# A change to a kernel

A Trainium2 kernel in raw Bass. Each change is traced through the code before it is run; then its result is given, and at the end why.

## The inputs

The reference program's inputs, by name, type and shape:

~~~text
L0_attn_hidden_states: float32 [1, 1024, 256]
L0_attn_q_proj_w: float32 [3072, 256]
L0_attn_kv_a_proj_w: float32 [128, 256]
L0_attn_kv_a_ln_w: float32 [64]
L0_attn_kv_b_proj_w: float32 [4096, 64]
L0_attn_o_proj_w: float32 [256, 2048]
L0_ffn_router_weight: float32 [64, 256]
L0_ffn_gate_up_proj: float32 [64, 256, 192]
L0_ffn_down_proj: float32 [64, 96, 256]
L1_attn_w_f: float32 [256, 256]
L1_attn_w_i: float32 [256, 256]
L1_attn_w_v: float32 [256, 256]
L1_attn_w_q: float32 [256, 256]
L1_attn_w_ro: float32 [256, 256]
L1_attn_w_aux: float32 [256, 256]
L1_attn_w_up: float32 [256, 256]
L1_attn_w_gate: float32 [256, 256]
L1_attn_w_down: float32 [256, 256]
L1_attn_init_state: float32 [256]
L1_ffn_router_w: float32 [256, 8]
L1_ffn_w1: float32 [8, 256, 1024]
L1_ffn_w2: float32 [8, 512, 256]
L1_ffn_w_gate: float32 [256, 1024]
L1_ffn_w_up: float32 [256, 1024]
L1_ffn_w_down: float32 [1024, 256]
~~~

## The kernel

This version passes the check below. Parts that the changes do not touch are left out, as marked.

~~~python
import concourse.bass as bass
from concourse import mybir
from contextlib import ExitStack
P = 128
T, HID = 1024, 256
TILES = T // P
HC = HID // P
HEADS, NOPE, ROPE, VDIM, RANK = 16, 128, 64, 128, 64
QDIM = NOPE + ROPE
PAIRS = HEADS // 2
LN_EPS, RMS_EPS = 1e-5, 1e-6
BANK = 512
MASKED = -1e30
E0, TOP0, CAP, I0 = 64, 8, 128, 96
SLOTS = E0 * CAP
ROW = HID + 2 * TOP0
E1, TOP1, I1, SH = 8, 2, 512, 1024
# ... lines 18 to 23 left out
BLOCKS = T * TOP1 // P + E1 - 1
# ... lines 25 to 27 left out
def build(nc, x, xT, wq, wq_ropeT, wkv_aT, kv_ln, wkv_b, woT, router0T, gate_up0, down0, w_in, init_state,
# ... lines 29 to 33 left out
    with ctx:
        def sb(name, shape, dt=f32):
            return ctx.enter_context(nc.sbuf_tensor(name, shape, dt))
        def sem(name):
            return ctx.enter_context(nc.semaphore(name))
# ... lines 39 to 58 left out
        ident = sb("ident", [P, P])
# ... lines 60 to 91 left out
        pT_hi = [xT_hi[:, 0, 0:BANK], xT_hi[:, 0, BANK:], xT_lo[:, 1, 0:BANK]]
        pT_lo = [xT_lo[:, 0, 0:BANK], xT_lo[:, 0, BANK:], xT_lo[:, 1, BANK:]]
# ... lines 94 to 96 left out
        sgd = sb("sgd", [P, 2, BANK])
# ... lines 98 to 104 left out
        x1 = x1_rows[:, :, 0:HID]
        homes, top_f = x1_rows[:, :, HID:HID + TOP0], x1_rows[:, :, HID + TOP0:]
# ... lines 107 to 109 left out
        earlier = sb("earlier", [P, P], bf16)
        ones_bf = sb("ones_bf", [P, P], bf16)
        iota_e = sb("iota_e", [P, E0])
        spare = cutB4(TILES, TOP0)
# ... lines 114 to 116 left out
        top_v = cutB4(TILES, TOP0)
        top_i = sb("top_i", [P, TILES, TOP0], u32)
# ... lines 119 to 121 left out
        onehot = wkb.rearrange("p h r -> p (h r)")[:, 0:TOP0 * E0].rearrange("p (a b) -> p a b", a=TOP0)
        placed = wkb.rearrange("p h r -> p (h r)")[:, TOP0 * E0:].rearrange("p (a b) -> p a b", a=TOP0)
        place8 = cutB4(TILES, TOP0)
        valid = sb("valid", [P, TILES, TOP0])
        slot = cutB4(TILES, TOP0)
        slot_t = sb("slot_t", [P, TOP0])
        RING = 8
        send_i = sb("send_i", [P, TILES, TOP0], i32)
        home_i = sb("home_i", [P, RING], i32)
        weight = sb("weight", [P, TILES, TOP0])
# ... lines 132 to 140 left out
        mine = area3[:, 7168 + E0:7168 + E0 + 4 * TOP0].rearrange("p (a e k) -> p a e k", a=2, e=2)
        home = area3[:, 7168 + 2 * E0:7168 + 2 * E0 + 2]
        gathered = cutC2(2, TOP0, HID)
# ... lines 144 to 155 left out
        x3T = cutD3(HC, T)
        SC = SH // P
# ... lines 158 to 162 left out
        hs = cutD3(SC, BANK)
# ... lines 164 to 166 left out
        hd, hdT = cutE3(BANK), cutE3(2, BANK)
        yd = hs[:, SC - 1, :].rearrange("p (u n) -> p u n", u=2)
        router1_s = sb("router1_s", [P, HC, E1])
        iota_b = sb("iota_b", [P, BLOCKS])
        iota_r = sb("iota_r", [P, TILES])
        lg1 = sb("lg1", [P, TILES, E1])
        tv1 = sb("tv1", [P, TILES, E1])
# ... lines 174 to 180 stand in the diff
        nblk = sb("nblk", [P, E1])
        ones_e = sb("ones_e", [P, E1])
        blk_end = sb("blk_end", [P, E1])
        blk_start = sb("blk_start", [P, E1])
        own_cmp = sb("own_cmp", [P, BLOCKS, E1])
        owner = sb("owner", [P, BLOCKS])
        owner_i = sb("owner_i", [P, BLOCKS], i32)
# ... lines 188 to 193 left out
        xe_d = nc.dram_tensor("xe_d", (SLOTS + T * TOP0, ROW), f32).ap()
        ye_d = nc.dram_tensor("ye_d", (SLOTS + T * TOP0, HID), f32).ap()
        banks = [ctx.enter_context(nc.psum_tensor(f"scores{u}", [P, 2 * BANK], f32)) for u in range(2)]
        pT = [ctx.enter_context(nc.psum_tensor(f"probsT_ps{u}", [P, BANK], f32)) for u in range(2)]
        misc = ctx.enter_context(nc.psum_tensor("misc_ps", [P, BANK], f32))
        acc = ctx.enter_context(nc.psum_tensor("acc_ps", [P, BANK], f32))
        ctx_ps = misc
        def out_of(n):
            return (half[3] if n > LAST_TWO and n % 2 else acc)[:, 0:HID]
        half = [banks[u][:, b * BANK:(b + 1) * BANK] for u in range(2) for b in range(2)]
        ld_x, ld_xT, ld_kv = (sem(n) for n in ("ld_x", "ld_xT", "ld_kv"))
        ld_head = [sem(f"ld_head{u}") for u in range(2)]
        consts, made = sem("consts"), sem("made")
        x_split, kv_ready, sq_done, keys_done, kT_ps, k_split, lat_split = (
            sem(n) for n in ("x_split", "kv_ready", "sq_done", "keys_done", "kT_ps", "k_split", "lat_split"))
        weff_ps, weff_f32, weff_split, wvo_ps, wvo_done, qT_ps, qT_done = (
            sem(n) for n in ("weff_ps", "weff_f32", "weff_split", "wvo_ps", "wvo_done", "qT_ps", "qT_done"))
        q_half, q_split, scores_ready, max_ready, probs_ready = (
            sem(n) for n in ("q_half", "q_split", "scores_ready", "max_ready", "probs_ready"))
        pT_ps, hi_done, lo_done, ctx_step, ctx_copied, rinv_done, out_ready, out_read = (
            sem(n) for n in ("pT_ps", "hi_done", "lo_done", "ctx_step", "ctx_copied", "rinv_done", "out_ready",
                             "out_read"))
        dve_w, dve_ln = sem("dve_w"), sem("dve_ln")
        dve_step, var_done, rstd_done, x1_done, stored = (
            sem(n) for n in ("dve_step", "var_done", "rstd_done", "x1_done", "stored"))
        block = ctx.enter_context(nc.Block())
        rows_zeroed, homes_made, home_step, home_done = (
            sem(n) for n in ("rows_zeroed", "homes_made", "home_step", "home_done"))
        zeroed, x1T_psd, x1T_done, logits_done, logits_read, chosen_done, place_done, place_read, send_done = (
            sem(n) for n in ("zeroed", "x1T_psd", "x1T_done", "logits_done", "logits_read", "chosen_done",
                             "place_done", "place_read", "send_done"))
        sent = [sem(f"sent0_{u}") for u in range(2)]
        consts0, route_step, exp0, weight_done = (
            sem(n) for n in ("consts0", "route_step", "exp0", "weight_done"))
        ld_gu = [sem(f"ld_gu{u}") for u in range(RING // 2)]
        ld_dn = [sem(f"ld_dn{u}") for u in range(RING // 2)]
        ld_xe = [sem(f"ld_xe{u}") for u in range(RING // 2)]
        moved = [sem(f"moved{u}") for u in range(RING)]
        xeT_ps, xeT_done, gu_ready, silu_done, h_done, ye_ps, ye_done = (
            sem(n) for n in ("xeT_ps", "xeT_done", "gu_ready", "silu_done", "h_done", "ye_ps", "ye_done"))
        (ld_wc, combined, comb_step, x2_done, x2T_psd, x2T_done, fi_ready, vq_ready,
         ug_ready, gates_done, mid_step, z_done, r_done, lu_done, mix_ready, mix_read, x3_done) = (
            sem(n) for n in ("ld_wc", "combined", "comb_step", "x2_done", "x2T_psd",
                             "x2T_done", "fi_ready", "vq_ready", "ug_ready", "gates_done", "mid_step", "z_done",
                             "r_done", "lu_done", "mix_ready", "mix_read", "x3_done"))
        gath = [sem(f"gath{u}") for u in range(2)]
        (ld_w1, ld_w2, ld_sh, ld_router1, x3T_ps, x3T_done, lg1_ready, d_step, ch1_done, pl1_ready, slots1_ready,
         sent1, tanh1, consts1, gs_ready, gs_silu, hs_done, sh_ready, sh_read, last_go) = (
            sem(n) for n in ("ld_w1", "ld_w2", "ld_sh", "ld_router1", "x3T_ps", "x3T_done", "lg1_ready", "d_step",
                             "ch1_done", "pl1_ready", "slots1_ready", "sent1", "tanh1", "consts1", "gs_ready",
                             "gs_silu", "hs_done", "sh_ready", "sh_read", "last_go"))
        ld_xd = [sem(f"ld_xd{u}") for u in range(2)]
        st_yd = [sem(f"st_yd{u}") for u in range(2)]
        (xdT_ps, xdT_half, xdT_done, w1_half, w1_split, w1_used, sgd_done, hd_done, hdT_ps, hdT_done, yd_ps, yd_done,
         final_step, result_done) = (
            sem(n) for n in ("xdT_ps", "xdT_half", "xdT_done", "w1_half", "w1_split", "w1_used", "sgd_done", "hd_done", "hdT_ps", "hdT_done", "yd_ps",
                             "yd_done", "final_step", "result_done"))
        st_out = [sem(f"st_out{u}") for u in range(2)]
        rec_ps = [[half[0], half[1], half[2]], [half[3], pT[0], pT[1]]]
        passed = sem("passed")
        root_done = sem("root_done")
        shw_half, shw_split, x3T_half, x3T_split = (sem(n) for n in ("shw_half", "shw_split", "x3T_half", "x3T_split"))
        x1_flat = x1_rows[:].rearrange("p t n -> p (t n)")
        def chain(eng, signal, base=0):
            count = [0]
            def link(ins):
                count[0] += 1
                ins.then_inc(signal, 1)
                eng.wait_ge(signal, base + count[0])
            return link
# ... lines 264 to 282 left out
        def w1_chunk(eng, i):
            e = eng.value_load(owner_i[0:1, bass.ds(i, 1)], min_val=0, max_val=E1 - 1)
# ... lines 285 to 288 left out
        def hold(eng, signal, value):
            eng.wait_ge(signal, value)
            eng.sem_inc(passed, 1)
# ... lines 292 to 321 left out
        def seat_of(what, n):
            return (pT + half[0:3])[seats[seat(what, n)]]
# ... lines 324 to 326 left out
        def row_of(n):
            if n < SHORT:
                return prob_rows[n % 20 // 2][:, n % 2 * BANK:(n % 2 + 1) * BANK]
# ... lines 330 to 336 left out
        def score_bank(n):
            if n < SHORT:
                return half[n % 4]
# ... lines 340 to 355 left out
        def _(sp):
# ... lines 357 to 412 left out
            sp.dma_start(init2[:], init_state).then_inc(ld_router1, 16)
            sp.dma_start(router1_s[:], router1.rearrange("(c p) e -> p c e", p=P)).then_inc(ld_router1, 16)
# ... lines 415 to 419 left out
            for u in range(2):
                sp.wait_ge(sent[u], 16 * TILES * TOP0 // 2)
# ... lines 422 to 427 left out
            homes_v = ye_d[SLOTS:, :].rearrange("(t p k) n -> t p (k n)", p=P, k=TOP0)
            def load_results(t):
                sp.dma_start(gathered[:, t % 2], homes_v[t].rearrange("p (k n) -> p k n", k=TOP0)).then_inc(gath[t % 2], 16)
            for u in range(RING):
                sp.wait_ge(moved[u], 16 * E0 // RING)
# ... lines 433 to 436 left out
            for t in range(TILES):
# ... lines 438 to 440 left out
                if t + 2 < E1:
                    load_w1(t + 2)
                if t >= TILES - 3:
                    dst, src = loads_sh[t - TILES + 3]
                    sp.dma_start(dst, src).then_inc(ld_sh, 16)
            sp.wait_ge(x3_done, TILES)
            for e in range(E1):
# ... lines 448 to 463 left out
        def _(pool):
            pool.memset(ident[:], 0.0).then_inc(made, 1)
# ... lines 466 to 468 left out
            pool.affine_select(out=ident[:], in_=ident[:], compare_op=ALU.not_equal, fill=1.0, base=0,
# ... lines 470 to 473 left out
            pool.tensor_copy(ident_bf[:], ident[:]).then_inc(consts, 1)
            pool.memset(zero_rows[:], 0.0).then_inc(consts0, 1)
            pool.memset(ones_bf[:], 1.0).then_inc(made, 1)
            pool.memset(earlier[:], 1.0).then_inc(made, 1)
            pool.memset(chosen_before[:, 0, :], 0.0).then_inc(made, 1)
            pool.wait_ge(made, 8)
            pool.affine_select(out=earlier[:], in_=earlier[:], compare_op=ALU.is_gt, fill=0.0, base=0,
# ... lines 481 to 483 left out
            pool.iota(spare, pattern=[[P, TILES], [T, TOP0]], base=SLOTS, channel_multiplier=1,
                      allow_small_or_imprecise_dtypes=True).then_inc(consts0, 1)
            pool.iota(iota_b[:], pattern=[[1, BLOCKS]], base=0, channel_multiplier=0,
                      allow_small_or_imprecise_dtypes=True).then_inc(consts1, 1)
            pool.iota(iota_r[:], pattern=[[P, TILES]], base=0, channel_multiplier=0,
                      allow_small_or_imprecise_dtypes=True).then_inc(consts1, 1)
            pool.memset(ones_e[:], 1.0).then_inc(consts1, 1)
            pool.memset(last_eps[:], LN_EPS).then_inc(consts1, 1)
            pool.iota(homes, pattern=[[P * TOP0, TILES], [1, TOP0]], base=SLOTS, channel_multiplier=TOP0,
                      allow_small_or_imprecise_dtypes=True).then_inc(homes_made, 1)
# ... lines 494 to 499 stand in the diff
                qt, h = divmod(2 * m, HEADS)
                two = qT[:, h * T:(h + 2) * T].rearrange("p (h t) -> p h t", h=2)[:, :, qt * P:(qt + 1) * P]
                if m >= 3:
                    pool.wait_ge(scores_ready, 2 * (m - 3) + 2)
                pool.tensor_copy(q_his[m % 3], two).then_inc(q_half, 1)
                pool.wait_ge(q_half, m + 1)
                pool.tensor_tensor(q_los[m % 3], two, q_his[m % 3].bitcast(f32), ALU.subtract).then_inc(q_split, 1)
# ... lines 507 to 509 left out
            def send(t, k):
                pool.wait_ge(send_done, t + 1)
                pool.indirect_dma_start(xe_d, bass.IndirectOffsetOnAxis(send_i[:, t, k:k + 1], 0),
                                        x1_rows[:, t, :], None).then_inc(sent[k % 2], 16)
# ... lines 514 to 518 left out
            def pool_slot(G, i, n):
# ... lines 520 to 522 left out
                if t == 0 and at == 0:
                    pool.wait_ge(homes_made, 2)
                    pool.wait_ge(rows_zeroed, 16 * ROWS_ZEROED)
                if 0 <= t < TILES - 1 and (t < TILES - 2 and at % 2 or t == TILES - 2 and at < TOP0):
                    send(t, at // 2 if t < TILES - 2 else at)
                if SETS + 2 <= G < GROUPS and (G % SETS, i) == (2, 0):
                    rstd_of(tile_of(G) - 1)
            head_slots(pool_slot)
            rstd_of(TILES - 1)
            for k in range(TOP0):
                send(TILES - 1, k)
            def send_home(e, u):
                hold(pool, ye_done, e + 1)
                hold(pool, home_done, e + 2 - u % 2)
                pool.indirect_dma_start(ye_d, bass.IndirectOffsetOnAxis(home_i[:, u:u + 1], 0),
                                        ye[:, u, :], None).then_inc(moved[u], 16)
            pool.wait_ge(zeroed, 16 * ZEROINGS)
            for e in range(RING):
                send_home(e, e)
            with pool.Fori(1, E0 // RING) as i:
                for u in range(RING):
                    send_home(RING * i + u, u)
# ... lines 545 to 553 left out
            for t in range(TILES):
                for k in range(TOP1):
                    pool.indirect_dma_start(xd_d, bass.IndirectOffsetOnAxis(slot1[:, t, k:k + 1], 0),
                                            x1[:, t, :], None).then_inc(sent1, 16)
            pool.wait_ge(st_yd[0], 16 * (BLOCKS - BLOCKS // 2))
            pool.wait_ge(st_yd[1], 16 * (BLOCKS // 2))
            for t in range(TILES):
                for k in range(TOP1):
                    pool.indirect_dma_start(last_rows[:, t, k, :], None, yd_d,
                                            bass.IndirectOffsetOnAxis(slot1[:, t, k:k + 1], 0)).then_inc(moved[t], 16)
# ... lines 564 to 566 left out
        def _(act):
# ... lines 568 to 570 left out
            def weff_copy(h, u):
                act.wait_ge(weff_ps, h + 1)
                act.copy(weff[:, u, :, 0:RANK],
# ... lines 574 to 604 left out
            def copy_ctx(G):
# ... lines 606 to 608 left out
                act.copy(ctxT[:, G % 2, :], ctx_ps[:]).then_inc(ctx_copied, 1)
            def copy_x1T(t):
# ... lines 611 to 613 left out
                act.copy(x1T[:], seat_of("rows", t)[:, 0:HID].rearrange("p (c n) -> p c n", c=HC)).then_inc(x1T_done, 1)
# ... lines 615 to 630 left out
            def expert_act(e, u):
                b = u % 2
                act.wait_ge(gu_ready, e + 1)
                act.activation(sg[:, b, :], half[b][0:I0, 0:P], ACT.Silu).then_inc(silu_done, 1)
            def expert_out(e, u):
                act.wait_ge(ye_ps, e + 1)
                if past(e, RING):
                    act.wait_ge(moved[u], turn(e, u) - 16)
                act.copy(ye[:, u, :], half[2 + u % 2][:, 0:HID]).then_inc(ye_done, 1)
# ... lines 640 to 651 left out
            def copy_x2T(t, u):
                act.wait_ge(x2T_psd, t + 1)
                act.copy(x2T[:, u], x1T_ps_c).then_inc(x2T_done, 1)
# ... lines 655 to 669 left out
                act.wait_ge(ug_ready, t + 1)
                act.activation(lgate[:, u], of(c[:, n:]), ACT.Silu).then_inc(gates_done, 1)
                read_out(t, u)
            def read_out(t, u):
                act.wait_ge(z_done, t + 1)
                if past(t, 2):
                    act.wait_ge(mix_ready, t - 1)
                act.activation(readout[:, u], zq[:, u], ACT.Silu, scale=0.5).then_inc(r_done, 1)
# ... lines 678 to 700 stand in the diff
                for n in range(b * SC, (b + 1) * SC):
                    act.wait_ge(gs_ready, n + 1)
                    if n >= 2:
                        act.wait_ge(hs_done, n - 1)
                    act.activation(sgd[:, n % 2, :], half[n % 2], ACT.Silu).then_inc(gs_silu, 1)
                    if n + 2 < (b + 1) * SC:
                        round_weights(n + 2)
            shared_act(0)
            def block_act(i, u):
# ... lines 710 to 712 left out
                act.activation(sgd[:, u, :], half[2 * u], ACT.Silu).then_inc(sgd_done, 1)
            def block_T(i, u):
# ... lines 715 to 717 left out
                act.copy(xdT_hi[:, u], x1T_ps_c).then_inc(xdT_half, 1)
            def round_w1(i, chunks, js):
                for j in js:
                    if past(i, 1):
                        act.wait_ge(w1_used, CHUNKS * (i - 1) + j + 1)
                    act.copy(w1_hi[j], chunks[j]).then_inc(w1_half, 1)
            def block_out(i, u):
# ... lines 725 to 727 left out
                act.copy(yd[:, u, :], acc[:, 0:HID]).then_inc(yd_done, 1)
# ... lines 729 to 731 left out
            act.wait_ge(gs_ready, SC)
            act.wait_ge(slots1_ready, 2)
            act.wait_ge(ld_w1, 16 * E1)
            round_w1(0, w1_chunk(act, 0), range(CHUNKS))
            act.wait_ge(hs_done, SC)
# ... lines 737 to 742 left out
            def block_steps(i, u):
                ahead = before(i, BLOCKS - 2)
                if ahead:
                    block_T(i + 2, u)
                    act.sem_inc(passed, 1)
# ... lines 748 to 753 left out
                if not before(i, BLOCKS - 2):
                    if before(i, BLOCKS - 1):
                        act.wait_ge(w1_used, CHUNKS * BLOCKS)
                    round_weights(SC + i - (BLOCKS - 2))
                block_out(i, u)
            block_steps(0, 0)
            block_steps(1, 1)
            with act.Fori(1, BLOCKS // 2 - 1) as i:
                for u in range(2):
                    block_steps(2 * i + u, u)
            for i in range(BLOCKS - 3, BLOCKS):
# ... lines 765 to 771 stand in the diff
        @block.vector
        def _(dve):
            dve.wait_ge(ld_xT, 16)
            dve.tensor_copy(xT_hi[:], xT_in[:]).then_inc(x_split, 1)
            dve.wait_ge(x_split, 1)
            dve.tensor_tensor(xT_lo[:], xT_in[:], xT_hi[:].bitcast(f32), ALU.subtract).then_inc(x_split, 1)
            def split_weff(h, u, i):
# ... lines 779 to 786 left out
            def wvo_copy(m):
                hold(dve, wvo_ps, 2 * m + 2)
                dve.tensor_copy(wvo[:, bass.ds(2 * m * HID, 2 * HID)], misc[:]).then_inc(wvo_done, 1)
            kv_ps = banks[1][:].rearrange("p (t n) -> p t n", t=TILES)
            dve.wait_ge(sq_done, 1)
            dve.tensor_reduce(ms[:], sq[:], AX.X, ALU.add).then_inc(dve_step, 1)
            dve.wait_ge(dve_step, 1)
            dve.tensor_scalar(ms[:], ms[:], 1.0 / RANK, RMS_EPS, ALU.mult, ALU.add).then_inc(dve_step, 1)
# ... lines 795 to 802 left out
            def split_keys(b):
                part = slice(b * BANK, (b + 1) * BANK)
                dve.wait_ge(kT_ps, b + 1)
                dve.tensor_copy(kT_hi[:, part], acc[:]).then_inc(k_split, 1)
                dve.wait_ge(k_split, 2 * b + 1)
                dve.tensor_tensor(kT_lo[:, part], acc[:], kT_hi[:, part].bitcast(f32), ALU.subtract).then_inc(k_split, 1)
# ... lines 809 to 830 left out
            def add_head(n):
# ... lines 832 to 839 left out
                dve.scalar_tensor_tensor(x1[:, t, :], out_of(n), rinv[:, s, k:k + 1], x1[:, t, :] if h else x_in[:, t, :],
                                         ALU.mult, ALU.add).then_inc(out_read, 1)
            def variance(k, src, eps, s=0):
# ... lines 843 to 846 left out
                dve.tensor_scalar(mv[:, s, 1:2], mv[:, s, 1:2], eps, None, ALU.add).then_inc(var_done, 1)
# ... lines 848 to 853 left out
            def attention_variance(t):
                dve.wait_ge(out_read, (t + 1) * HEADS)
                variance(t, x1[:, t, :], LN_EPS)
            def finish_tile(t):
                normalise(t, x1[:, t, :], x1[:, t, :]).then_inc(x1_done, 1)
# ... lines 859 to 864 left out
            def choose(t):
# ... lines 866 to 879 left out
                if t + 1 < TILES:
                    dve.tensor_tensor(chosen_before[:, t + 1, :], chosen_before[:, t, :], chosen[:, t, :],
                                      ALU.add).then_inc(route_step, 1)
                else:
                    dve.sem_inc(route_step, 1)
                yield
            def assign(t):
                done = 13 * t + 5
                shape = [P, TOP0, E0]
# ... lines 889 to 898 left out
                dve.tensor_reduce(place8[:, t, :], placed, AX.X, ALU.add).then_inc(route_step, 1)
# ... lines 900 to 905 left out
                dve.scalar_tensor_tensor(slot[:, t, :], slot_t[:], float(E0), top_f[:, t, :], ALU.mult,
                                         ALU.add).then_inc(route_step, 1)
# ... lines 908 to 915 left out
                dve.tensor_tensor(send_i[:, t, :], slot_t[:], spare[:, t, :], ALU.add).then_inc(send_done, 1)
                dve.sem_inc(route_step, 1)
# ... lines 918 to 978 left out
            link = chain(dve, route_step, 13 * TILES)
            shape = [P, TILES, TOP0]
            dve.tensor_tensor(weight[:], top_v, top_v[:, :, 0:1].broadcast_to(shape), ALU.subtract).then_inc(exp0, 1)
            dve.wait_ge(exp0, 2)
            link(dve.tensor_reduce(wsum[:], weight[:], AX.X, ALU.add))
            link(dve.reciprocal(wsum[:], wsum[:]))
            link(dve.tensor_tensor(weight[:], weight[:], wsum[:].unsqueeze(2).broadcast_to(shape), ALU.mult))
# ... lines 986 to 991 left out
            def gated(e, u):
# ... lines 993 to 995 left out
                dve.tensor_tensor(hT[:, u % 2, :], sg[:, u % 2, :], half[u % 2][0:I0, P:2 * P], ALU.mult).then_inc(h_done, 1)
            def find_mine(e, u):
# ... lines 998 to 1000 left out
                shape = [P, 2, TOP0]
                dve.tensor_tensor(mine[:, 0], xe[:, u:u + 2, HID + TOP0:],
# ... lines 1003 to 1005 left out
                dve.tensor_tensor(mine[:, 1], mine[:, 0], xe[:, u:u + 2, HID:HID + TOP0], ALU.mult).then_inc(home_step, 2)
            def find_home(e, u):
                dve.wait_ge(home_step, 3 * e + 4)
                if past(e, RING):
                    dve.wait_ge(moved[u], turn(e, u) - 16)
                    dve.wait_ge(moved[u + 1], turn(e, u) - 16)
                dve.tensor_reduce(home, mine[:, 1], AX.X, ALU.add).then_inc(home_step, 2)
# ... lines 1013 to 1044 left out
            def combine(t, u):
                if past(t, 1):
                    dve.wait_ge(x2_done, t)
                for k in range(TOP0):
                    if k == 0:
                        dve.wait_ge(gath[u], 8 * (t - u) + 16)
                    g, w = gathered[:, u, k, :], weight_flat[:, bass.ds(t * TOP0 + k, 1)]
                    total = (y_even, y_odd)[k % 2]
                    if k >= 2:
                        dve.wait_ge(comb_step, TOP0 * t + k - 1)
                    if k == 1:
                        ins = dve.tensor_scalar(total, g, w, None, ALU.mult)
                    else:
                        ins = dve.scalar_tensor_tensor(total, g, w, total if k else x1_flat[:, bass.ds(t * ROW, HID)],
                                                       ALU.mult, ALU.add)
                    ins.then_inc(comb_step, 1)
                dve.wait_ge(comb_step, TOP0 * (t + 1))
                dve.tensor_tensor(y_even, y_even, y_odd, ALU.add).then_inc(combined, 1)
# ... lines 1063 to 1067 left out
            def middle(t, u):
                link = chain(dve, mid_step, 3 * t)
                dve.wait_ge(gates_done, 4 * t + 3)
                link(dve.scalar_tensor_tensor(value[:, u], igate[:, u], 1.0, value[:, u], ALU.add, ALU.mult))
                for c in range(HC):
                    init = init2[:, c:c + 1] if isinstance(t, int) and t == 0 else state[:, 1 - u, c, P - 1:P]
                    link(dve.tensor_tensor_scan(state[:, u, c, :], forget[:, u, c, :], value[:, u, c, :], init,
                                                ALU.mult, ALU.add))
# ... lines 1076 to 1082 left out
            def add_mix(t, u):
                dve.wait_ge(mix_ready, t + 1)
                dve.wait_ge(x2T_done, 2 * t + 2)
                if past(t, 1):
                    dve.wait_ge(x3_done, t)
                dve.tensor_tensor(y[:], acc[:, 0:HID], x1_flat[:, bass.ds(t * ROW, HID)], ALU.add).then_inc(mix_read, 1)
                dve.wait_ge(mix_read, t + 1)
                variance(rank3(t), y[:], LN_EPS, 1)
            def finish_mix(t, u):
                normalise(rank3(t), y[:], x1_flat[:, bass.ds(t * ROW, HID)], 1).then_inc(x3_done, 1)
            weight_flat = weight[:].rearrange("p t k -> p (t k)")
            dve.wait_ge(ld_router1, 32)
            dve.tensor_scalar(init2[:], init2[:], 2.0, None, ALU.mult).then_inc(dve_step, 1)
            dve.wait_ge(weight_done, 1)
            dve.wait_ge(dve_step, 4)
            combine(0, 0)
            def step(t, u):
                if before(t, TILES - 1):
                    combine(t + 1, 1 - u)
                if past(t, 1):
                    add_mix(t - 1, 1 - u)
                middle(t, u)
# ... lines 1105 to 1115 stand in the diff
                for m, w in enumerate((sh_g, sh_u)):
                    ins = dve.tensor_tensor(shw_lo[:, n % 2, m], w[:, :, k * P:(k + 1) * P],
                                            shw_hi[:, n % 2, m].bitcast(f32), ALU.subtract)
                ins.then_inc(shw_split, 1)
            def split_x3(b):
                for c in range(HC):
                    part = slice(b * BANK, (b + 1) * BANK)
                    dve.wait_ge(x3T_half, HC * b + c + 1)
                    dve.tensor_tensor(x3T_lo[:, c, part], x3T[:, c, part], x3T_hi[:, c, part].bitcast(f32),
                                      ALU.subtract).then_inc(x3T_split, 1)
            def shared_gated(b, c):
# ... lines 1127 to 1140 stand in the diff
            link(ins)
            for t in range(TILES):
                ins = dve.max_index(ti1[:, t, :], tv1[:, t, :], lg1[:, t, :])
            link(ins)
            dve.tensor_tensor(weight1[:, :, 0:1], tv1[:, :, 1:2], tv1[:, :, 0:1], ALU.subtract).then_inc(tanh1, 1)
            link(dve.tensor_copy(tf1[:], ti1[:]))
            sh4 = [P, TILES, E1]
# ... lines 1148 to 1160 stand in the diff
            link(dve.tensor_tensor(blk_cmp[:], pl1[:, TILES, :].unsqueeze(2).broadcast_to(sh5),
                                   iota_r[:].unsqueeze(1).broadcast_to(sh5), ALU.is_gt))
            link(dve.tensor_reduce(nblk[:], blk_cmp[:], AX.X, ALU.add))
# ... lines 1164 to 1175 stand in the diff
            link(dve.tensor_reduce(owner[:], own_cmp[:], AX.X, ALU.add))
            dve.tensor_scalar(owner_i[:], owner[:], float(E1 - 1), None, ALU.min).then_inc(slots1_ready, 1)
            dve.wait_ge(tanh1, 2)
            link(dve.tensor_scalar(weight1[:, :, 0:1], weight1[:, :, 1:2], -0.5, 0.5, ALU.mult, ALU.add))
            link(dve.tensor_scalar(weight1[:, :, 1:2], weight1[:, :, 1:2], 0.5, 0.5, ALU.mult, ALU.add))
# ... lines 1181 to 1191 stand in the diff
                if past(i, 1):
                    dve.wait_ge(hdT_ps, i)
                dve.tensor_tensor(hd, sgd[:, u, :], half[2 * u + 1], ALU.mult).then_inc(hd_done, 1)
            def block_hT(i, u):
                dve.wait_ge(hdT_ps, i + 1)
                if past(i, 2):
                    dve.wait_ge(yd_ps, i - 1)
                dve.tensor_copy(hdT[:, u, :], pT[u][:]).then_inc(hdT_done, 1)
            def block_T(i, u):
                dve.wait_ge(xdT_half, i + 1)
                dve.tensor_tensor(xdT_lo[:, u], misc[:, 0:HID].rearrange("p (c n) -> p c n", c=HC), xdT_hi[:, u].bitcast(f32),
# ... lines 1203 to 1208 left out
            dve.wait_ge(ld_w1, 16 * E1)
# ... lines 1210 to 1220 left out
            def block_dve(i, u):
# ... lines 1222 to 1225 left out
                if ahead:
                    dve.sem_inc(passed, 1)
# ... lines 1228 to 1233 left out
                if not before(i, BLOCKS - 2):
                    split_weights(SC + i - (BLOCKS - 2))
            def last_sum(t):
                link = chain(dve, final_step, t)
                dve.wait_ge(moved[t], 16 * (E0 // RING + TOP1))
                if t < TILES // 2:
                    dve.wait_ge(sh_read, t + 1)
                link(dve.scalar_tensor_tensor(result[:, t, :], last_rows[:, t, 0, :], weight1[:, t, 0:1],
                                              (shared if t < TILES // 2 else x1)[:, t, :], ALU.mult, ALU.add))
                dve.scalar_tensor_tensor(result[:, t, :], last_rows[:, t, 1, :], weight1[:, t, 1:2], result[:, t, :],
                                         ALU.mult, ALU.add).then_inc(last_go, 1)
# ... lines 1245 to 1247 left out
            def last_shared(t):
                dve.wait_ge(sh_ready, t + 1)
                dve.wait_ge(last_go, t + 1)
                dve.tensor_tensor(result[:, t, :], result[:, t, :], pT[t % 2][:, 0:HID], ALU.add).then_inc(sh_read, 1)
# ... lines 1252 to 1269 left out
            for c in range(SC):
                if c == SC - 1:
                    for u in range(2):
                        dve.wait_ge(st_yd[u], 16 * (BLOCKS // 2 + (1 - u) * (BLOCKS % 2)))
                shared_gated(1, c)
                if c + 2 < SC:
                    split_weights(SC + c + 2)
                if c >= 2:
                    last_sum(c - 2)
            last_sum(SC - 2)
            last_sum(SC - 1)
# ... lines 1281 to 1294 left out
        def _(pe):
# ... lines 1296 to 1300 left out
            def run_idle(n):
                for _ in range(n):
                    pe.matmul(misc[:, 0:P], ident[:], ident[:], start=True, stop=True)
            pe.wait_ge(consts, 1)
            run_idle(IDLE_START)
# ... lines 1306 to 1312 left out
            def absorb(h, u, i):
# ... lines 1314 to 1322 left out
                pe.matmul(misc[:, u * HID:(u + 1) * HID], wv_h[:, u].rearrange("p a r -> p (a r)"), wo_h[:, u, :],
                          start=True, stop=True).then_inc(wvo_ps, 1)
            def project_q(h, u):
# ... lines 1326 to 1328 left out
                for b in range(2):
                    for c in range(HC):
                        last = product3(banks[u][:, b * BANK:(b + 1) * BANK],
                                        (weff_hi[:, u, c, :], weff_lo[:, u, c, :]),
                                        (xT_hi[:, c, b * BANK:(b + 1) * BANK], xT_lo[:, c, b * BANK:(b + 1) * BANK]),
# ... lines 1334 to 1339 left out
            def transpose_keys(b):
                pe.wait_ge(k_split, 2 * b) if b else pe.wait_ge(keys_done, TILES + 1)
                for t in range(4 * b, 4 * b + 4):
                    last = pe.transpose(acc[:, t % 4 * P:(t % 4 + 1) * P], keys[:, t, :], ident[:])
# ... lines 1344 to 1358 left out
            def scores(n):
# ... lines 1360 to 1365 left out
                for b in range(0, L, BANK):
                    w = min(BANK, L - b)
# ... lines 1368 to 1386 left out
            def transpose_probs(G, k):
# ... lines 1388 to 1390 left out
                for i in range(QUAD):
                    last = pe.transpose(seat_of("block", b)[:, i * P:(i + 1) * P],
                                        row_of(QUAD * G + i)[:, k * P:(k + 1) * P], ident[:])
# ... lines 1394 to 1417 left out
            def transpose_x1(t):
                pe.wait_ge(x1_done, t + 1)
                take_seat("rows", t)
                for c in range(HC):
                    last = pe.transpose(seat_of("rows", t)[:, c * P:(c + 1) * P], x1[:, t, c * P:(c + 1) * P], ident[:])
# ... lines 1423 to 1430 left out
            def count_places(t):
# ... lines 1432 to 1435 left out
                pe.matmul(place_ps, earlier[:], chosen[:, t, :], start=False, stop=True).then_inc(place_done, 1)
# ... lines 1437 to 1451 left out
                    if k >= 2:
                        context(G - 1, k - 2)
            def pe_slot(G, i, n):
                steps(G, 2 * i)
                for m in heads_at(n):
                    scores(m)
                steps(G, 2 * i + 1)
# ... lines 1459 to 1468 stand in the diff
                    pe.wait_ge(xeT_done, e - 1)
                for c in range(HC):
                    last = pe.transpose(pT[u % 2][:, c * P:(c + 1) * P], xe[:, u, c * P:(c + 1) * P], ident[:])
                last.then_inc(xeT_ps, 1)
            def gate_up(e, u):
                b = u % 2
                pe.wait_ge(xeT_done, e + 1)
# ... lines 1476 to 1478 left out
                for part in range(2):
                    for c in range(HC):
                        last = pe.matmul(half[b][0:I0, part * P:(part + 1) * P],
# ... lines 1482 to 1484 left out
            def down(e, u):
# ... lines 1486 to 1490 left out
                pe.matmul(half[2 + b][:, 0:HID], hT[:, b, :], dn_w[:, u, :], start=True, stop=True).then_inc(ye_ps, 1)
# ... lines 1492 to 1509 left out
            def transpose_x2(t, u):
                pe.wait_ge(x2_done, t + 1)
                for c in range(HC):
                    last = pe.transpose(misc[:, c * P:(c + 1) * P], x2[:, u, c * P:(c + 1) * P], ident[:])
# ... lines 1514 to 1523 left out
            def mix(t, u):
                pe.wait_ge(r_done, t + 1)
                pe.wait_ge(lu_done, t + 1)
                if past(t, 1):
                    pe.wait_ge(mix_read, t)
                for m, src in enumerate((readout, local)):
                    for c in range(HC):
                        last = pe.matmul(acc[:, 0:HID], src[:, u, c, :], wo_c[:, m, c, :], start=m + c == 0,
                                         stop=m + c == HC)
# ... lines 1533 to 1538 stand in the diff
                    pe.wait_ge(lu_done, t - 1)
                project(t, u, 0)
                if past(t, 1):
                    mix(t - 1, 1 - u)
                project(t, u, 1)
                if before(t, TILES - 1):
                    transpose_x2(t + 1, 1 - u)
                project(t, u, 2)
# ... lines 1547 to 1566 stand in the diff
                pe.wait_ge(shw_split, n + 1)
                if k == 0:
                    pe.wait_ge(x3T_split, HC * (b + 1))
                if n >= 2:
                    pe.wait_ge(hs_done, n - 1)
                block = slice(b * BANK, (b + 1) * BANK)
                for m, bank in enumerate((half[n % 2], half[2 + n % 2])):
                    for c in range(HC):
# ... lines 1575 to 1577 left out
            def shared_out(b, between=lambda q: None):
                pe.wait_ge(hs_done, (b + 1) * SC)
                for q in range(4):
# ... lines 1581 to 1583 left out
                    for k in range(SC):
                        last = pe.matmul(pT[q % 2][:, 0:HID], hs[:, k, q * P:(q + 1) * P], sh_d[:, k, :],
                                         start=k == 0, stop=k == SC - 1)
                    last.then_inc(sh_ready, 1)
            def block_T(i, u):
# ... lines 1589 to 1591 left out
                for c in range(HC):
                    last = pe.transpose(misc[:, c * P:(c + 1) * P], xd[:, u, c * P:(c + 1) * P], ident[:])
                last.then_inc(xdT_ps, 1)
            def first_rows(q):
                if q >= 2:
                    block_T(q - 2, q - 2)
            shared_in(0, 0)
            shared_in(0, 1)
# ... lines 1600 to 1606 stand in the diff
            shared_out(0, first_rows)
            def owner_of(i):
                return pe.value_load(owner_i[0:1, bass.ds(i, 1)], min_val=0, max_val=E1 - 1)
            def block_in(i, u):
                pe.wait_ge(xdT_done, i + 1)
                if past(i, 2):
                    pe.wait_ge(hd_done, i - 1)
                for part in range(2):
                    for c in range(HC):
# ... lines 1616 to 1618 left out
                        product3(half[2 * u + part], (xdT_hi[:, u, c, :], xdT_lo[:, u, c, :]), (w1_hi[j], w1_lo[j]),
                                 c == 0, c == HC - 1).then_inc(w1_used, 1)
            def block_hT(i, u):
# ... lines 1622 to 1624 left out
                for c in range(I1 // P):
                    last = pe.transpose(pT[u][:, c * P:(c + 1) * P], hd[:, c * P:(c + 1) * P], ident[:])
                last.then_inc(hdT_ps, 1)
            def block_out(i, u, e):
# ... lines 1629 to 1631 left out
                for c in range(I1 // P):
                    last = pe.matmul(acc[:, 0:HID], hdT[:, u, c * P:(c + 1) * P],
# ... lines 1634 to 1636 left out
            def block_pe(i, u):
# ... lines 1638 to 1640 left out
                pe.sem_inc(passed, 1)
# ... lines 1642 to 1647 left out
            pe.wait_ge(ld_w1, 16 * E1)
            pe.wait_ge(ld_w2, 16 * E1)
# ... lines 1650 to 1658 left out
            for k in range(SC):
# ... lines 1660 to 1702 left out
~~~

## The check

Each version is built for the chip and then run in the instruction-level simulator with its race detector on. The run must end, and the outputs must be finite and agree with the reference within bounds. A version can fail by a data race, a semaphore race, a deadlock, NaN or inf, wrong values, a read of memory that it has not written, or a refusal by the build. The simulator fills memory that was never written with NaN and refuses most reads of bytes that still belong to an earlier tile.

## Change 1, to the kernel above

~~~diff
--- before.py
+++ after.py
@@ -174,7 +174,8 @@
         ti1 = sb("ti1", [P, TILES, E1], u32)
         tf1 = sb("tf1", [P, TILES, E1])
         oh1 = sb("oh1", [P, TILES, TOP1, E1])
-        ch1 = sb("ch1", [P, TILES, E1], bf16)
+        tally = sb("tally", [P, 3, 4 + TILES, E1], bf16)
+        ch1 = tally[:, 0, 4:, :]
         cb1 = sb("cb1", [P, TILES + 1, E1], bf16)
         pl1 = sb("pl1", [P, TILES + 1, E1])
         blk_cmp = sb("blk_cmp", [P, E1, TILES])
@@ -494,6 +495,7 @@
             pool.iota(no_home, pattern=[[1, E0]], base=0, channel_multiplier=E0,
                       allow_small_or_imprecise_dtypes=True).then_inc(homes_made, 1)
             pool.memset(cb1[:, 0, :], 0.0).then_inc(consts1, 1)
+            pool.memset(tally[:], 0.0).then_inc(consts1, 1)
             pool.wait_ge(dve_step, 2)
             pool.tensor_tensor(rms[:], ms[:], minus_half[:], ALU.pow).then_inc(dve_step, 1)
             def split_q(m):
@@ -678,23 +680,28 @@
             x1T_ps_c = misc[:, 0:HID].rearrange("p (c n) -> p c n", c=HC)
             copy_x2T(0, 0)
             steps_two(act, gates)
-            for b in range(2):
-                act.wait_ge(x3T_ps, b + 1)
-                act.copy(x3T[:, 0, b * BANK:(b + 1) * BANK], half[b]).then_inc(x3T_done, 1)
             def round_weights(n):
                 k = n % SC
                 if n >= 2:
                     act.wait_ge(gs_ready, n - 1)
                 for m, w in enumerate((sh_g, sh_u)):
                     act.copy(shw_hi[:, n % 2, m], w[:, :, k * P:(k + 1) * P]).then_inc(shw_half, 1)
-            act.wait_ge(x3T_done, 4)
-            act.wait_ge(ld_sh, 48)
-            round_weights(0)
-            for b in range(2):
+            def round_x3(b):
                 for c in range(HC):
                     act.copy(x3T_hi[:, c, b * BANK:(b + 1) * BANK],
                              x3T[:, c, b * BANK:(b + 1) * BANK]).then_inc(x3T_half, 1)
+            act.wait_ge(ld_sh, 48)
+            round_weights(0)
+            for c in range(HC):
+                act.wait_ge(x3T_ps, c + 1)
+                act.copy(x3T[:, c, 0:BANK], half[2 * c]).then_inc(x3T_done, 1)
+            act.wait_ge(x3T_done, HC)
+            round_x3(0)
+            act.wait_ge(x3T_ps, 3)
+            act.copy(x3T[:, 0, BANK:], half[1]).then_inc(x3T_done, 1)
             round_weights(1)
+            act.wait_ge(x3T_done, 2 * HC)
+            round_x3(1)
             act.wait_ge(tanh1, 1)
             act.activation(weight1[:, :, 1:2], weight1[:, :, 0:1], ACT.Tanh, scale=0.5).then_inc(tanh1, 1)
             def shared_act(b):
@@ -765,7 +772,7 @@
                 block_steps(i, i % 2)
             act.wait_ge(hd_done, BLOCKS)
             shared_act(1)
-            act.wait_ge(consts1, 5)
+            act.wait_ge(consts1, 6)
             for t in range(TILES // 2, TILES):
                 act.wait_ge(dve_ln, 2 * (3 * TILES + t) + 2)
                 act.activation(root[:, t:t + 1], mv[:, t, 1:2], ACT.Sqrt, bias=last_eps[:]).then_inc(root_done, 1)
@@ -1105,11 +1112,6 @@
                 if past(t, 1):
                     finish_mix(t - 1, 1 - u)
             steps_two(dve, step)
-            add_mix(TILES - 1, 1)
-            finish_mix(TILES - 1, 1)
-            for b in range(2):
-                dve.wait_ge(x3T_ps, b + 3)
-                dve.tensor_copy(x3T[:, 1, b * BANK:(b + 1) * BANK], half[2 + b]).then_inc(x3T_done, 1)
             def split_weights(n):
                 k = n % SC
                 dve.wait_ge(shw_half, 2 * n + 2)
@@ -1127,14 +1129,16 @@
                 n = b * SC + c
                 dve.wait_ge(gs_silu, n + 1)
                 dve.tensor_tensor(hs[:, c, :], sgd[:, n % 2, :], half[2 + n % 2], ALU.mult).then_inc(hs_done, 1)
-            dve.wait_ge(ld_sh, 48)
-            dve.wait_ge(x3T_done, 4)
             split_weights(0)
+            add_mix(TILES - 1, 1)
+            finish_mix(TILES - 1, 1)
+            dve.wait_ge(x3T_ps, 4)
+            dve.tensor_copy(x3T[:, 1, BANK:], half[3]).then_inc(x3T_done, 1)
             split_x3(0)
             split_weights(1)
             link = chain(dve, d_step)
             dve.wait_ge(lg1_ready, 1)
-            dve.wait_ge(consts1, 5)
+            dve.wait_ge(consts1, 6)
             link(dve.tensor_copy(lg1[:], misc[:, 0:TILES * E1].rearrange("p (t e) -> p t e", t=TILES)))
             for t in range(TILES):
                 ins = dve.max(tv1[:, t, :], lg1[:, t, :])
@@ -1148,13 +1152,13 @@
             for k in range(TOP1):
                 link(dve.tensor_tensor(oh1[:, :, k, :], iota_e[:, 0:E1].unsqueeze(1).broadcast_to(sh4),
                                        tf1[:, :, k:k + 1].broadcast_to(sh4), ALU.is_equal))
-            link(dve.tensor_tensor(ch1[:], oh1[:, :, 0, :], oh1[:, :, 1, :], ALU.add))
-            for t in range(TILES):
-                link(dve.tensor_tensor(cb1[:, t + 1, :], cb1[:, t, :], ch1[:, t, :], ALU.add))
+            link(dve.tensor_tensor(ch1, oh1[:, :, 0, :], oh1[:, :, 1, :], ALU.add))
+            shared_gated(0, 0)
+            split_weights(2)
+            for m in range(3):
+                onto = tally[:, m + 1, 4:, :] if m < 2 else cb1[:, 1:, :]
+                link(dve.tensor_tensor(onto, tally[:, m, 4:, :], tally[:, m, 4 - 2 ** m:4 + TILES - 2 ** m, :], ALU.add))
             dve.sem_inc(ch1_done, 1)
-            for c in range(2):
-                shared_gated(0, c)
-                split_weights(c + 2)
             dve.wait_ge(pl1_ready, 1)
             link(dve.tensor_copy(pl1[:], acc[:, 0:(TILES + 1) * E1].rearrange("p (t e) -> p t e", e=E1)))
             sh5 = [P, E1, TILES]
@@ -1164,12 +1168,16 @@
             link(dve.tensor_tensor_scan(blk_end[:], ones_e[:], nblk[:], 0.0, ALU.mult, ALU.add))
             link(dve.tensor_tensor(blk_start[:], blk_end[:], nblk[:], ALU.subtract))
             link(dve.tensor_scalar(blk_start[:], blk_start[:], float(P), None, ALU.mult))
+            shared_gated(0, 1)
+            split_weights(3)
             link(dve.tensor_tensor(pl1[:, 0:TILES, :], pl1[:, 0:TILES, :],
                                    blk_start[:].unsqueeze(1).broadcast_to(sh4), ALU.add))
             for k in range(TOP1):
                 link(dve.tensor_tensor(oh1[:, :, k, :], oh1[:, :, k, :], pl1[:, 0:TILES, :], ALU.mult))
             link(dve.tensor_reduce(sl1[:], oh1[:], AX.X, ALU.add))
             dve.tensor_copy(slot1[:], sl1[:]).then_inc(slots1_ready, 1)
+            shared_gated(0, 2)
+            split_weights(4)
             sh6 = [P, BLOCKS, E1]
             link(dve.tensor_tensor(own_cmp[:], blk_end[:].unsqueeze(1).broadcast_to(sh6),
                                    iota_b[:].unsqueeze(2).broadcast_to(sh6), ALU.is_le))
@@ -1181,11 +1189,12 @@
             def add_shared(t):
                 dve.wait_ge(sh_ready, t + 1)
                 dve.tensor_tensor(shared[:, t, :], pT[t % 2][:, 0:HID], x1[:, t, :], ALU.add).then_inc(sh_read, 1)
-            split_x3(1)
-            for c in range(2, SC):
+            for c in range(3, SC):
                 shared_gated(0, c)
                 if c + 2 < SC:
                     split_weights(c + 2)
+                if c == 3:
+                    split_x3(1)
             def block_gated(i, u):
                 dve.wait_ge(sgd_done, i + 1)
                 dve.wait_ge(w1_used, CHUNKS * (i + 1))
@@ -1459,10 +1468,17 @@
                 if 0 <= G - 2 < GROUPS:
                     output(QUAD * (G - 2) + i)
             head_slots(pe_slot)
+            run_idle(6)
             transpose_x1(TILES - 1)
             route(TILES - 1)
             pe.wait_ge(logits_read, TILES)
             count_places(TILES - 1)
+            run_idle(14)
+            pe.wait_ge(send_done, TILES)
+            run_idle(12)
+            for j in range(TOP0):
+                pe.wait_ge(sent[j % 2], 16 * ((TILES - 1) * TOP0 // 2 + j // 2 + 1))
+                run_idle(5)
             def transpose_rows(e, u):
                 pe.wait_ge(ld_xe[u // 2], turn(e, u))
                 if past(e, 2):
@@ -1533,6 +1549,13 @@
                 last.then_inc(mix_ready, 1)
             pe.wait_ge(ld_wc, 32)
             pe.wait_ge(ye_done, E0)
+            run_idle(8)
+            for u in range(RING - 4, RING):
+                pe.wait_ge(moved[u], 16 * E0 // RING)
+                run_idle(5)
+            run_idle(10)
+            pe.wait_ge(gath[0], 16)
+            run_idle(20)
             def step(t, u):
                 pe.wait_ge(x2T_done, 2 * t + 1)
                 if past(t, 2):
@@ -1547,20 +1570,28 @@
             transpose_x2(0, 0)
             steps_two(pe, step)
             mix(TILES - 1, 1)
+            def transpose_x3(tiles):
+                for c in range(HC):
+                    for t in tiles:
+                        last = pe.transpose(half[2 * c + t // 4][:, t % 4 * P:(t % 4 + 1) * P],
+                                            x1[:, t, c * P:(c + 1) * P], ident[:])
+                        if t % 4 == 3:
+                            last.then_inc(x3T_ps, 1)
+            def route1(b):
+                pe.wait_ge(x3T_done, HC * (b + 1))
+                for t in range(4 * b, 4 * b + 4):
+                    for c in range(HC):
+                        last = pe.matmul(misc[:, t * E1:(t + 1) * E1], x3T[:, c, t * P:(t + 1) * P], router1_s[:, c, :],
+                                         start=c == 0, stop=c == HC - 1)
+                return last
+            pe.wait_ge(x3_done, TILES - 1)
+            transpose_x3(range(4))
+            transpose_x3(range(4, TILES - 1))
+            pe.wait_ge(ld_router1, 32)
+            route1(0)
             pe.wait_ge(x3_done, TILES)
-            for c in range(HC):
-                for t in range(TILES):
-                    last = pe.transpose(half[2 * c + t // 4][:, t % 4 * P:(t % 4 + 1) * P],
-                                        x1[:, t, c * P:(c + 1) * P], ident[:])
-                    if t % 4 == 3:
-                        last.then_inc(x3T_ps, 1)
-            pe.wait_ge(x3T_done, 4)
-            pe.wait_ge(ld_router1, 32)
-            for t in range(TILES):
-                for c in range(HC):
-                    last = pe.matmul(misc[:, t * E1:(t + 1) * E1], x3T[:, c, t * P:(t + 1) * P], router1_s[:, c, :],
-                                     start=c == 0, stop=c == HC - 1)
-            last.then_inc(lg1_ready, 1)
+            transpose_x3([TILES - 1])
+            route1(1).then_inc(lg1_ready, 1)
             pe.wait_ge(ld_sh, 48)
             def shared_in(b, k):
                 n = b * SC + k
@@ -1600,7 +1631,7 @@
             pe.wait_ge(ch1_done, 1)
             n = TILES * E1
             pe.matmul(acc[:, 0:n], ones_bf[:], cb1[:, 0:TILES, :].rearrange("p t e -> p (t e)"), start=True, stop=False)
-            pe.matmul(acc[:, 0:n], earlier[:], ch1[:].rearrange("p t e -> p (t e)"), start=False, stop=True)
+            pe.matmul(acc[:, 0:n], earlier[:], ch1.rearrange("p t e -> p (t e)"), start=False, stop=True)
             pe.matmul(acc[:, n:n + E1], ones_bf[:], cb1[:, TILES, :], start=True, stop=True).then_inc(pl1_ready, 1)
             for k in range(2, SC):
                 shared_in(0, k)
~~~

### Trace

1. Hunks in order.
 - Buffers: `ch1` becomes a view of `tally` [P, 3, 12, 8] bf16, 576 bytes per partition.
 - Pool: one more memset, `consts1` to 6.
 - ACT: x3T copies reordered; `round_weights(0)` moves ahead of them; `round_x3` appears. Semaphores `x3T_ps`, `x3T_done`, `x3T_half`; banks `half[0..3]`.
 - ACT and DVE waits on `consts1` go from 5 to 6.
 - DVE: `split_weights(0)` goes before `add_mix(7)`; one x3T copy is left; `ld_sh` and `x3T_done` waits are removed; the prefix sum takes three steps; `shared_gated(0, 0..2)` and `split_x3(1)` move.
 - PE, after the heads: `run_idle` calls plus waits on `send_done` and `sent`.
 - PE, before the middle: `run_idle` calls plus waits on `moved[4..7]` and `gath[0]`.
 - PE: x3 transposes and router matmuls split by half; `ch1.rearrange` replaces `ch1[:].rearrange`.

2. `consts1`: `iota_b`, `iota_r`, `ones_e`, `last_eps` and `cb1[:, 0, :]` made 5, and `tally` makes 6. Both printed waits ask for 6, the printed total.

3. Prefix sum. Rows 0..3 of all three planes are zero, and DVE waits for `consts1` before writing `ch1`.
 - m=0 adds rows 3..10 to rows 4..11 into plane 1. m=1 adds rows 2..9 of plane 1 into plane 2. m=2 adds rows 0..7 of plane 2 into `cb1[:, 1:, :]`.
 - Row 7 of the result therefore sums all eight tiles. Each count is at most 8, exact in bf16.
 - Every step is under `link`, which waits on `d_step`, so reads follow writes; `dve.sem_inc(ch1_done, 1)` comes after the last wait. `ch1` is 64 adjacent elements per partition, so `(t e)` merges.

4. x3T hand-off. Is a bank read before it is full?
 - `transpose_x3(range(4))` increments `x3T_ps` to 1 (`half[0]`) and 2 (`half[2]`). Tiles 4..6 fill parts of `half[1]` and `half[3]` without an increment. Tile 7 gives 3 (`half[1]`) and 4 (`half[3]`).
 - ACT waits 1, 2, 3 and copies `half[0]`, `half[2]`, `half[1]`; DVE waits 4 and copies `half[3]`. The mapping agrees.
 - ACT reads `half[0]` and `half[2]` while PE writes `half[1]` and `half[3]`, which are different banks.

5. Can `x3T_done` >= 2 be met by the wrong copy? DVE's increment needs `x3T_ps` 4, which PE reaches only after `route1(0)` has waited for 2, and both of those are ACT's. The waits for 4 take the total: three from ACT, one from DVE. This order is sound.

6. Does waiting for only `x3_done` 7 expose tile 7's banks? `mix(TILES - 1, 1)` precedes the transposes and waits `r_done` 8 and `lu_done` 8. ACT issues tile 7's readout after its gates, on a FIFO queue, so its printed bank reads are past. Some DVE gate lines and the aliases of `x3T` and `shw_hi` are left out. `route1(0)` writes `misc` columns 0..31 and `route1(1)` 32..63; each accumulation pair closes before the next opens, so clearing the bank's bits loses no sum.

7. DVE's removed waits. `split_weights(0)` waits `shw_half` 2, and ACT writes those after `act.wait_ge(ld_sh, 48)`, which covers `sh_g` and `sh_u`. `split_x3(0)` waits `x3T_half`, raised after ACT's `x3T_done` wait. `split_x3(1)` waits 3 and 4, raised after the wait for 4.

8. Is there a cycle? `split_weights(0)` needs ACT past gates(7), which needs `z_done` 8 from `middle(7)`, earlier on DVE. The third `ld_sh` load is in sp's trip t=7, whose leading waits are left out.
 - Later, `shared_gated(0, 0)` needs `gs_silu` 1, behind `tanh1` 1, which DVE raised before. `split_weights(2)` needs `shw_half` 6, from ACT after n=0.
 - PE's `shared_in(0, 0)` and `(0, 1)` need `shw_split` 1 and 2, then PE waits `ch1_done`. At k=2 it needs `shw_split` 3 and `hs_done` 1, both already given.
 - For c=3..7 the splits are 5, 6, 7 and then none, and 2, 3, 4 were made above. Every index is made once, and no cycle shows.

9. `run_idle` writes `misc[:, 0:P]`. Does it overwrite live data? After the heads, the context copies from `misc` feed `ctxT`, which the last outputs need. The bank of `place_ps` is left out. Before the middle, the printed expert lines use `half` and `pT`.

10. Waits in the second idle block. `moved[u]` >= 128 is 8 sends of 16 per semaphore, the whole of that phase; later increments follow `st_yd`, hence PE's own later work. `gath[0]` >= 16 is one load, and the next on that semaphore should follow tile 0's combine. Each has one meaning.

11. Waits in the first idle block: `pe.wait_ge(sent[j % 2], 16 * ((TILES - 1) * TOP0 // 2 + j // 2 + 1))`.
 - j=0: `sent[0]` >= 464. j=2: 480. j=4: 496. j=6: 512. `sent[1]` takes the same values for j=1, 3, 5, 7. The total per semaphore is 512, so the waits can end.
 - Who raises 449..464? Pool runs `for k in range(TOP0): send(TILES - 1, k)`. Each `send` waits only for `send_done` 8, so k=0, 2, 4, 6 are issued onto `sent[0]` with no wait between them.

12. Does queue order make 464 mean k=0? No: the Trainium skill's DMA page says a DMA runs on engines that finish independently, and that two DMAs in flight sharing a semaphore let a wait for the earlier pass on increments of the later. So 464 can be met by part of k=0 and part of k=2; 480 and 496 have the same fault. Even tile 6's sends are not waited for before tile 7's. Only 512 is a total.

13. Is it harmless because PE only runs idle matmuls afterwards? For values, yes: the rows are read only after sp's total wait, `16 * TILES * TOP0 // 2`. The ambiguity of the wait itself remains, and it is what a semaphore race names. The other DMA waits traced take a total or have one transfer in flight per semaphore.

14. Weighing. Arithmetic, banks, shared-expert order and counts hold on the printed lines. The intermediate `sent` waits are the one definite fault, met at the end of attention before any other change matters. A semaphore race is the forecast. What remains open is whether the detector treats one Pool queue's completions as ordered; if it does, the version should pass.

Verdict before the run: it fails with a semaphore race (chance of passing: 36 in 100).

### Result

The version failed with a semaphore race.

~~~text
SemaphoreRace: PE (I-9582) waits for semaphore $154 sent0_0 >= 464, which can be met by Pool (I-479) (incremented it to 16), Pool (I-495) (incremented it to 32), Pool (I-513) (incremented it to 48), Pool (I-529) (incremented it to 64), Pool (I-545) (incremented it to 80), Pool (I-561) (incremented it to 96), Pool (I-579) (incremented it to 112), Pool (I-595) (incremented it to 128), Pool (I-611) (incremented it to 144), Pool (I-627) (incremented it to 160), Pool (I-645) (incremented it to 176), Pool (I-661) (incremented it to 192), Pool (I-677) (incremented it to 208), Pool (I-693) (incremented it to 224), Pool (I-711) (incremented it to 240), Pool (I-727) (incremented it to 256), Pool (I-743) (incremented it to 272), Pool (I-759) (incremented it to 288), Pool (I-777) (incremented it to 304), Pool (I-793) (incremented it to 320), Pool (I-809) (incremented it to 336), Pool (I-825) (increm
~~~

## Trying a fix

Step 11 and step 12 found this: PE's wait for `sent0_0 >= 464` is j=0 of the idle loop. The message lists Pool increments to 16, 32 and up to 336, and is cut inside the next. The repair counts only totals: 512 on each of `sent[0]` and `sent[1]`.

~~~diff
--- before.py
+++ after.py
@@ -1477,7 +1477,7 @@
             pe.wait_ge(send_done, TILES)
             run_idle(12)
-            for j in range(TOP0):
-                pe.wait_ge(sent[j % 2], 16 * ((TILES - 1) * TOP0 // 2 + j // 2 + 1))
-                run_idle(5)
+            for u in range(2):
+                pe.wait_ge(sent[u], 16 * TILES * TOP0 // 2)
+                run_idle(5 * TOP0 // 2)
             def transpose_rows(e, u):
                 pe.wait_ge(ld_xe[u // 2], turn(e, u))
~~~

Each wait now asks for 512, all 32 sends of its semaphore, so no uncounted increment exists; sp already waits for the same values. Pool's sends need nothing from PE after `send_done` 8, so no cycle is added, and the 40 idle matmuls remain. The waits on `moved` and `gath[0]` look ordered. The main risk is a data race hidden by this report: earlier writes of `x3T`, `shw_hi` and `shw_lo` may meet left-out aliases. Chance of passing: 66 in 100.

The patched version passed the check.

The run confirms that total waits cure the fault for the check, and that no data race on `x3T`, `shw_hi` or `shw_lo` was hidden in the simulator; the patched version was not run on a chip. All 40 idle matmuls remain, but in two blocks of 20 after totals, so the pacing send by send is given up. The remark on `moved` and `gath[0]` rested partly on left-out lines.

## Why change 1 failed

The deciding rule, where a wait counts DMA increments, is that an uncounted increment is safe only if ordered after the wait or after the increments that the wait counted. The Trainium skill's DMA page gives the reason: a DMA's engines finish independently, so an intermediate count does not say which transfer landed. Before the change the printed readers of `sent` took only the total, in `sp.wait_ge(sent[u], 16 * TILES * TOP0 // 2)`, which also guards the sent rows.

On a chip. Only the checker objects to this; by the code and the pages no harm to the result on a chip follows (not run).

The trace in hindsight. Steps 11 and 12 decided it and hold. The result settles step 14's doubt for this wait: the detector does not treat the increments of Pool's sends on `sent[0]` as ordered. Step 9 left the idle writes to `misc` open on left-out lines; the patched version keeps those idle blocks and passed, which settles them for the simulator only. Step 6 rested partly on left-out gate lines and aliases, and step 10 guessed that the next `gath[0]` load follows tile 0's combine; the pass bears both out for the simulator.

To carry over. When a change adds a wait for an intermediate count on a DMA semaphore, check that every increment the wait does not count is ordered after the wait, or after all the increments that it counts. Several DMAs inside the count may be in flight together. Where the DMAs outside the count may be in flight with those inside it, raise the threshold until it counts them too, as the total does here, even if the wait merely paces idle work.
